# A change to a kernel

A Trainium2 kernel in raw Bass. Each change is traced through the code before it is run; then its result is given, and at the end why.

## The inputs

From the reference program:

~~~python
kernel_name = 'mk_gnn_preln_d2_gnn_r64_dba9a5'
~~~

The reference program's inputs, by name, type and shape:

~~~text
x: float32 [100000, 16]
src: int32 [50000]
dst: int32 [50000]
edge_attr_16: float32 [50000, 16]
edge_attr_8: float32 [50000, 8]
L0_gnn_W1: float32 [8, 64]
L0_gnn_b1: float32 [64]
L0_gnn_W2: float32 [64, 256]
L0_gnn_b2: float32 [256]
L0_gnn_root: float32 [16, 16]
L0_gnn_bias: float32 [16]
L0_gnn_ln_w: float32 [16]
L0_gnn_ln_b: float32 [16]
L1_gnn_W_msg: float32 [16, 256]
L1_gnn_b_msg: float32 [256]
L1_gnn_W_attn: float32 [16, 256]
L1_gnn_b_attn: float32 [256]
~~~

## The kernel

This version passes the check below. Parts that the changes do not touch are left out, as marked.

~~~python
from contextlib import ExitStack
import concourse.bass as bass
from concourse import mybir
F32 = mybir.dt.float32
I32 = mybir.dt.int32
BF16 = mybir.dt.bfloat16
ALU = mybir.AluOpType
ACT = mybir.ActivationFunctionType
X = mybir.AxisListType.X
N = 100000
E = 50000
C = 16
P = 125
T = E // P
CT = 8
CE = CT * P
NCH = T // CT
NP = N // P
NS = NP // NCH
W = C * C
HID = 64
K8 = 8
ENDS = 2 * T
EP = 100
EG = ENDS // EP
SPLITC = E // 8 // (NCH // 2)
NB = 10
NN = NP // NB
EPS = 1e-5
SKIP = float(1 << 20)
BIG = 3.0e38
LINKS1 = 52
STEPS = NCH * 4
class Chain:
    def __init__(self, sem):
        self.sem, self.count, self.loop = sem, 0, None
    def next(self):
        self.count += 1
        if self.loop is None:
            return self.count
        i, first, per = self.loop
        return i * per + (self.count - first * per)
    def enter(self, i, first, per):
        self.loop = (i, first, per)
        self.start = self.count
    def leave(self, times):
        per = self.loop[2]
        assert self.count - self.start == per, (self.count, self.start, per)
        self.count = self.start + times * per
        self.loop = None
def gnn_kernel(nc, x, src_cols, dst, dst_cols, ends, end_cols, ea16T, ea8T, W1, b1, W2, b2, root, bias, ln_w, ln_b,
               Wm, bm, Wa, ba, ident, fold, out, part=2):
    agg_tab = nc.dram_tensor("agg_tab", [N, C + 1], F32, kind="Internal").ap()
    ft_tab = nc.dram_tensor("ft_tab", [N, C], F32, kind="Internal").ap()
    x1_tab = nc.dram_tensor("x1_tab", [N, C], F32, kind="Internal").ap()
    stack_tab = nc.dram_tensor("stack_tab", [6 * C, E], BF16, kind="Internal").ap()
    flag_tab = nc.dram_tensor("flag_tab", [E], F32, kind="Internal").ap()
    with ExitStack() as ctx:
        def sb(name, shape, dt=F32):
            return ctx.enter_context(nc.sbuf_tensor(name, shape, dt))
        def sem(name):
            return ctx.enter_context(nc.semaphore(name))
        def sem2(name):
            return [sem(f"{name}_even"), sem(f"{name}_odd")]
        hb = sb("hb", [P, NP * C])
        ident_sb = sb("ident_sb", [128, 128])
# ... lines 67 to 82 left out
        live_e = sb("live_e", [128, ENDS])
        idx_e = sb("idx_e", [EP, EG], I32)
        bound0 = sb("bound0", [C + 1, ENDS])
        bound1 = sb("bound1", [128, 3, 2, ENDS])
        ARENA = 26000
        arena = sb("arena", [128, ARENA])
        place = [0]
        def carve(rows, cols, dt=F32):
            words = cols if dt != BF16 else cols // 2
            a = arena[0:rows, place[0]:place[0] + words]
            place[0] += words
            assert place[0] <= ARENA, place[0]
            return a if dt == F32 else a.bitcast(dt)
# ... lines 96 to 117 left out
        place[0] = 0
# ... lines 119 to 132 left out
        place[0] = base
# ... lines 134 to 140 left out
        place[0] = 0
        src1 = [carve(P, CT, I32) for _ in range(2)]
        rows1 = [carve(P, CT * C).rearrange("p (t c) -> p t c", c=C) for _ in range(2)]
        h1 = [carve(P, CT * C).rearrange("p (t c) -> p t c", c=C) for _ in range(2)]
        sq1 = carve(P, CT * C).rearrange("p (t c) -> p t c", c=C)
# ... lines 146 to 148 left out
        dsb = [carve(P, CE, I32) for _ in range(2)]
        dc1 = [carve(P, 2 * CT).rearrange("p (k t) -> p k t", k=2) for _ in range(2)]
        sc1 = [carve(P, CT, I32) for _ in range(2)]
        base1 = place[0]
        Sm = [carve(P, CT * P).rearrange("p (t e) -> p t e", t=CT) for _ in range(2)]
        Lm = [carve(P, CT * P).rearrange("p (t e) -> p t e", t=CT) for _ in range(2)]
        En = [carve(P, 4 * W).rearrange("p (t m w) -> p t m w", t=2, m=2) for _ in range(4)]
        Mx = [carve(128, 4 * P).rearrange("p (h e) -> p h e", h=2) for _ in range(2)]
        MT = [carve(P, 2 * W).rearrange("p (t w) -> p t w", t=2) for _ in range(2)]
        dd = [carve(P, 2 * W).rearrange("p (t w) -> p t w", t=2) for _ in range(2)]
        ex = [carve(P, 2 * W).rearrange("p (t w) -> p t w", t=2) for _ in range(2)]
        lnd = carve(P, 2 * W).rearrange("p (t w) -> p t w", t=2)
        Rd = [carve(P, 2 * W).rearrange("p (t w) -> p t w", t=2) for _ in range(2)]
        at = carve(P, 2 * W).rearrange("p (t w) -> p t w", t=2)
        wv = [carve(P, 2 * W).rearrange("p (t w) -> p t w", t=2) for _ in range(2)]
        vr = [carve(P, 2 * C).rearrange("p (t c) -> p t c", t=2) for _ in range(2)]
        fts = [carve(P, CT * C).rearrange("p (t c) -> p t c", t=CT) for _ in range(2)]
        top1, place[0] = place[0] - 2 * CT * C, base1
        bm_m, bm_x, bm_c, bm_w, bm_a, bm_r = (carve(128, 2 * ENDS).rearrange("p (h e) -> p h e", h=2) for _ in range(6))
        bm_nf, bm_sf = (carve(128, ENDS) for _ in range(2))
        end_ft = carve(EP, EG * C).rearrange("p (g c) -> p g c", g=EG)
        fin = [carve(P, NN * C) for _ in range(3)]
        assert place[0] <= top1
        bank = [ctx.enter_context(nc.psum_tensor(f"bank{i}", [128, 512], F32)) for i in range(8)]
        s_const = sem("s_const")
        s_dload = sem("s_dload")
# ... lines 175 to 216 left out
        l1_in = sem2("l1_in")
        l1_got = sem2("l1_got")
        l1_gate = sem("l1_gate")
        l1_ones = sem("l1_ones")
        l1_pre = sem("l1_pre")
        l1_A = sem("l1_A")
        l1_e = sem("l1_e")
        l1_T = sem("l1_T")
        l1_M = sem("l1_M")
        l1_MT = sem("l1_MT")
        l1_MTc = sem("l1_MTc")
        l1_B = sem("l1_B")
        l1_d = sem("l1_d")
        l1_ex = sem("l1_ex")
        l1_D = sem("l1_D")
        l1_ln = sem("l1_ln")
        l1_R = sem("l1_R")
        l1_w = sem("l1_w")
        l1_F = sem("l1_F")
        l1_Fc = sem("l1_Fc")
        l1_put = sem2("l1_put")
        b_d = sem("b_d")
        b_x = sem("b_x")
# ... lines 240 to 245 left out
        f_out = [sem(f"f_out{k}") for k in range(3)]
        def wait_pos(eng, s, value):
            if not (isinstance(value, int) and value <= 0):
                eng.wait_ge(s, value)
        def valid(i, k):
            return not isinstance(i, int) or 0 <= 8 * i + k < STEPS
        def run_slots(eng, slot):
            for k in range(8):
                slot(0, k)
            with eng.Fori(1, STEPS // 8) as i:
                for k in range(8):
                    slot(i, k)
            for k in range(4):
                slot(STEPS // 8, k)
        block = ctx.enter_context(nc.Block())
        def bcast_rows(ap, rows, cols):
            return ap.rearrange("(a n) -> a n", a=1).broadcast_to([rows, cols])
        x_part = x.rearrange("(p n) c -> p (n c)", p=P)
        @block.sync
        def _(sp):
# ... lines 266 to 288 left out
            def load(i, b):
                c = 2 * i + b
                if not (isinstance(i, int) and i == 0):
                    sp.wait_ge(l0_msg, c - 1)
                    sp.wait_ge(l0_seg, c - 1)
                sp.dma_start(src0[b], src_cols[:, bass.ds(c * CT, CT)]).then_inc(l0_in[b], 16)
                sp.dma_start(ea8[b], ea8T[:, bass.ds(c * CE, CE)]).then_inc(l0_in[b], 16)
                sp.dma_start(dstb[b], bcast_rows(dst[bass.ds(c * CE, CE)], P, CE)).then_inc(l0_in[b], 16)
                sp.dma_start(xin[b][:, CT:, :].rearrange("p t c -> p (t c)"),
                             x_part[:, bass.ds(c * NS * C, NS * C)]).then_inc(l0_in[b], 16)
                if b == 1:
                    if not (isinstance(i, int) and i == 0):
# ... lines 301 to 305 left out
            with sp.Fori(1, NCH // 2) as i:
                load(i, 0)
                load(i, 1)
            sp.wait_ge(l0_put[0], 128 * (NCH // 2))
            sp.wait_ge(l0_put[1], 128 * (NCH // 2))
            sp.wait_ge(l0_end, 16 * EG)
            sp.wait_ge(l0_rootc, NCH)
            sp.wait_ge(sp_out, 96 * (NCH // 2))
            for k in range(NB):
                if k >= 2:
# ... lines 316 to 322 left out
                return
            sp.wait_ge(n_x1, NB)
            sp.wait_ge(n_out, 16 * NB)
            def load1(i, b):
                c = 2 * i + b
                if not (isinstance(i, int) and i == 0):
                    sp.wait_ge(l1_F, 4 * (c - 1))
                sp.dma_start(src1[b], src_cols[:, bass.ds(c * CT, CT)]).then_inc(l1_in[b], 16)
                sp.dma_start(stk[b][0:6 * C, :], stack_tab[:, bass.ds(c * CE, CE)]).then_inc(l1_in[b], 16)
                sp.dma_start(flg[b], bcast_rows(flag_tab[bass.ds(c * CE, CE)], 128, CE)).then_inc(l1_in[b], 16)
                sp.dma_start(dsb[b], bcast_rows(dst[bass.ds(c * CE, CE)], P, CE)).then_inc(l1_in[b], 16)
            load1(0, 0)
            load1(0, 1)
            with sp.Fori(1, NCH // 2) as i:
                load1(i, 0)
                load1(i, 1)
            sp.wait_ge(l1_put[0], 128 * (NCH // 2))
            sp.wait_ge(l1_put[1], 128 * (NCH // 2))
            sp.wait_ge(b_put, 16 * EG)
            for k in range(NB + 2):
                if k < NB:
# ... lines 344 to 358 left out
            def gather(i, b):
                pool.wait_ge(l0_in[b], 64 * (i + 1))
                pool.sem_inc(l0_gate, 1)
                for t in range(CT):
                    pool.indirect_dma_start(out=xin[b][:, t, :], out_offset=None, in_=x,
                                            in_offset=bass.IndirectOffsetOnAxis(ap=src0[b][:, t:t + 1], axis=0)
                                            ).then_inc(l0_got[b], 16)
            def scatter(i, b):
                pool.wait_ge(l0_segc, 2 * i + b + 1)
                pool.sem_inc(l0_gate, 1)
                for t in range(CT):
                    pool.indirect_dma_start(out=agg_tab, out_offset=bass.IndirectOffsetOnAxis(ap=sc0[b][:, t:t + 1], axis=0),
                                            in_=segs[b][:, t, :], in_offset=None,
                                            bounds_check=N - 1, oob_is_err=False).then_inc(l0_put[b], 16)
# ... lines 373 to 395 left out
            def gather1(i, b):
                c = 2 * i + b
                pool.wait_ge(l1_in[b], 64 * (i + 1))
                if not (isinstance(i, int) and i == 0):
                    pool.wait_ge(l1_pre, c - 1)
                pool.sem_inc(l1_gate, 1)
                for t in range(CT):
                    pool.indirect_dma_start(out=rows1[b][:, t, :], out_offset=None, in_=x1_tab,
                                            in_offset=bass.IndirectOffsetOnAxis(ap=src1[b][:, t:t + 1], axis=0)
                                            ).then_inc(l1_got[b], 16)
            def scatter1(i, b):
                pool.wait_ge(l1_Fc, 2 * i + b + 1)
                pool.sem_inc(l1_gate, 1)
                for t in range(CT):
                    pool.indirect_dma_start(out=ft_tab, out_offset=bass.IndirectOffsetOnAxis(ap=sc1[b][:, t:t + 1], axis=0),
                                            in_=fts[b][:, t, :], in_offset=None,
                                            bounds_check=N - 1, oob_is_err=False).then_inc(l1_put[b], 16)
# ... lines 413 to 427 left out
        def _(pe):
            pe.wait_ge(s_const, 16 * 28)
            pe.wait_ge(s_ones, 1)
            def weights(i, b, s):
                c = 2 * i + b
                if not (isinstance(i, int) and i == 0 and b == 0 and s < 2):
                    pe.wait_ge(l0_prod, 4 * c + s - 1)
                for k in range(2):
                    t = 2 * s + k
                    ins = pe.matmul(bank[s % 2][0:P, k * W:(k + 1) * W], hid[b][:, t * P:(t + 1) * P], w2_sb[:, :],
                                    start=True, stop=True)
                ins.then_inc(l0_w, 1)
# ... lines 440 to 493 left out
            def edge_weights(i, k):
                b, s = (k % 8) // 4, k % 4
                n = 8 * i + k
                if s == 0:
                    if isinstance(i, int):
                        pe.wait_ge(l1_in[b], 64 * (n // 8 + 1))
                    else:
                        pe.wait_ge(l1_in[b], 64 * (i + k // 8 + 1))
                for t in range(2):
                    wait_pos(pe, l1_e, 2 * n + t - 1)
                    pe.matmul(bank[t][0:P, :], stk[b][:, (2 * s + t) * P:(2 * s + t + 1) * P], wstack[:, :],
                              start=True, stop=True).then_inc(l1_A, 1)
            def slot(i, k):
                if valid(i, k):
                    edge_weights(i, k)
                k -= 1
                if valid(i, k):
                    n = 8 * i + k
                    pe.wait_ge(l1_e, 2 * n + 2)
                    wait_pos(pe, l1_M, n)
                    for t in range(2):
                        for h in range(2):
                            ins = pe.transpose(bank[2][:, (2 * h + t) * P:(2 * h + t + 1) * P],
                                               En[k % 4][:, t, 1, h * 128:(h + 1) * 128], ident_sb[0:P, 0:P])
                    ins.then_inc(l1_T, 1)
                if valid(i, k - 1):
                    n, q, b, s = 8 * i + k - 1, (k - 1) % 2, ((k - 1) % 8) // 4, (k - 1) % 4
                    pe.wait_ge(l1_M, n + 1)
                    wait_pos(pe, l1_MTc, n)
                    for t in range(2):
                        for h in range(2):
                            ins = pe.transpose(bank[3][0:P, (2 * t + h) * 128:(2 * t + h + 1) * 128],
                                               Mx[q][:, h, t * P:(t + 1) * P], ident_sb[:, :])
                    ins.then_inc(l1_MT, 1)
                    pe.wait_ge(l1_MTc, n + 1)
                    wait_pos(pe, l1_d, n)
                    if s == 0:
                        wait_pos(pe, l1_Fc, (n // 4 if isinstance(n, int) else 2 * i + (k - 1) // 4) - 1)
                    for t in range(2):
                        tt = 2 * s + t
                        pe.matmul(bank[4][0:P, t * W:(t + 1) * W], Lm[b][:, tt, :], MT[q][:, t, :], start=True, stop=True)
                        for h in range(2):
                            ins = pe.matmul(bank[7][:, b * 96 + h * 16 + 2 * tt:b * 96 + h * 16 + 2 * tt + 2],
                                            MT[q][:, t, h * 128:(h + 1) * 128], Lm[b][:, tt, 0:P:P - 1],
                                            start=True, stop=True)
                    ins.then_inc(l1_B, 1)
                if valid(i, k - 2):
                    n, q, b, s = 8 * i + k - 2, k % 2, ((k - 2) % 8) // 4, (k - 2) % 4
                    pe.wait_ge(l1_ex, n + 1)
                    wait_pos(pe, l1_ln, n)
                    for t in range(2):
                        tt = 2 * s + t
                        pe.matmul(bank[5][0:P, t * W:(t + 1) * W], Sm[b][:, tt, :], ex[q][:, t, :], start=True, stop=True)
                        for h in range(2):
                            ins = pe.matmul(bank[7][:, b * 96 + 32 + h * 16 + 2 * tt:b * 96 + 32 + h * 16 + 2 * tt + 2],
                                            ex[q][:, t, h * 128:(h + 1) * 128], Sm[b][:, tt, 0:P:P - 1],
                                            start=True, stop=True)
                    ins.then_inc(l1_D, 1)
                if valid(i, k - 3):
                    n, q, b, s = 8 * i + k - 3, (k - 3) % 2, ((k - 3) % 8) // 4, (k - 3) % 4
                    pe.wait_ge(l1_w, n + 1)
                    for t in range(2):
                        tt = 2 * s + t
                        pe.matmul(bank[6][0:P, b * 128 + tt * C:b * 128 + (tt + 1) * C], Sm[b][:, tt, :], vr[q][:, t, :],
                                  start=True, stop=True)
                        for h in range(2):
                            ins = pe.matmul(bank[7][:, b * 96 + 64 + h * 16 + 2 * tt:b * 96 + 64 + h * 16 + 2 * tt + 2],
                                            wv[q][:, t, h * 128:(h + 1) * 128], Sm[b][:, tt, 0:P:P - 1],
                                            start=True, stop=True)
                    ins.then_inc(l1_F, 1)
            run_slots(pe, slot)
            pe.wait_ge(b_q, 1)
            for g in range(EG):
                for h in range(2):
                    ins = pe.matmul(bank[0][0:EP, g * C:(g + 1) * C], bm_a[:, h, g * EP:(g + 1) * EP], fold_sb[:, :],
# ... lines 569 to 571 left out
        def _(act):
# ... lines 573 to 589 left out
            def chunk(i, b):
# ... lines 591 to 602 left out
                nc.scalar.activation(hT, bank[4][:, 0:256].rearrange("p (g e) -> p g e", g=2)[:, :, 0:P],
                                     ACT.Copy).then_inc(l0_htc, 1)
                act.wait_ge(l0_root, c + 1)
                nc.scalar.activation(rr[:, bass.ds(c * NS * C, NS * C)], bank[5][0:P, 0:NS * C],
                                     ACT.Copy).then_inc(l0_rootc, 1)
                act.wait_ge(l0_seg, c + 1)
                if not (isinstance(i, int) and i == 0):
                    act.wait_ge(l0_put[b], 128 * i)
                nc.scalar.activation(bound0[:, bass.ds(c * 2 * CT, 2 * CT)], bank[7][0:C + 1, 0:2 * CT], ACT.Copy)
                nc.scalar.activation(segs[b].rearrange("p t c -> p (t c)"), bank[6][0:P, 0:CT * (C + 1)],
                                     ACT.Copy).then_inc(l0_segc, 1)
                if b == 1:
                    act.wait_ge(sp_done, i + 1)
                    for j, k in enumerate((0, 0, 1, 1, 0, 2)):
                        act.dma_start(stack_tab[j * C:(j + 1) * C, :].rearrange("c (b n) -> (c b) n", b=8)
                                      [:, bass.ds(i * SPLITC, SPLITC)], spb[:, k, :]).then_inc(sp_out, 16)
            chunk(0, 0)
            chunk(0, 1)
# ... lines 621 to 624 left out
            nc.scalar.activation(end_seg.rearrange("p g c -> p (g c)"), bank[6][0:EP, 0:EG * (C + 1)],
                                 ACT.Copy).then_inc(l0_runc, 1)
            for k in range(NB):
                act.wait_ge(n_sq, k + 1)
# ... lines 629 to 641 left out
                act.wait_ge(n_out, 16 * (NB + 1))
            if part == 1:
                return
            def slot(i, k):
                if valid(i, k - 1):
                    n, q = 8 * i + k - 1, (k - 1) % 2
                    act.wait_ge(l1_MT, n + 1)
                    wait_pos(act, l1_B, n - 1)
                    nc.scalar.activation(MT[q], bank[3][0:P, :].rearrange("p (t w) -> p t w", t=2),
                                         ACT.Copy).then_inc(l1_MTc, 1)
                if valid(i, k - 2):
                    n, q = 8 * i + k - 2, k % 2
                    act.wait_ge(l1_d, n + 1)
                    wait_pos(act, l1_w, n - 1)
                    nc.scalar.activation(ex[q], dd[q], ACT.Exp).then_inc(l1_ex, 1)
                    act.wait_ge(l1_D, n + 1)
                    nc.scalar.activation(lnd, bank[5][0:P, :].rearrange("p (t w) -> p t w", t=2),
                                         ACT.Ln).then_inc(l1_ln, 1)
                    act.wait_ge(l1_ln, n + 1)
                    nc.scalar.activation(Rd[q], lnd, ACT.Exp, scale=-1.0).then_inc(l1_R, 1)
                if valid(i, k - 3) and (k - 3) % 4 == 3:
                    b = ((k - 3) % 8) // 4
                    c = 2 * i + (k - 3) // 4
                    act.wait_ge(l1_F, 4 * c + 4)
                    wait_pos(act, l1_put[b], 128 * (i + (k - 3) // 8))
                    nc.scalar.activation(bound1[:, :, :, bass.ds(c * 2 * CT, 2 * CT)],
                                         bank[7][:, b * 96:(b + 1) * 96].rearrange("p (m h e) -> p m h e", m=3, h=2),
                                         ACT.Copy)
                    nc.scalar.activation(fts[b].rearrange("p t c -> p (t c)"), bank[6][0:P, b * 128:(b + 1) * 128],
                                         ACT.Copy).then_inc(l1_Fc, 1)
            run_slots(act, slot)
            act.wait_ge(b_d, 1)
            nc.scalar.activation(bm_c[:, :, :], bm_c[:, :, :], ACT.Exp).then_inc(b_x, 1)
            nc.scalar.activation(bm_w[:, :, :], bm_w[:, :, :], ACT.Exp).then_inc(b_x, 1)
            act.wait_ge(b_f, 1)
            nc.scalar.activation(end_ft.rearrange("p g c -> p (g c)"), bank[0][0:EP, 0:EG * C],
                                 ACT.Copy).then_inc(b_fc, 1)
        @block.vector
        def _(dve):
            ch = Chain(s_dve)
            V = nc.vector
            def link(ins):
                ins.then_inc(s_dve, 1)
                dve.wait_ge(s_dve, ch.next())
            def rstd(y, v, t, total):
                link(V.tensor_scalar(v, total, 1.0 / C, EPS, ALU.mult, ALU.add))
                link(V.tensor_scalar(y.bitcast(I32), v.bitcast(I32), -0.5, 1597463007.0, ALU.mult, ALU.add))
                for _ in range(3):
                    link(V.scalar_tensor_tensor(t, y, -0.5, v, ALU.mult, ALU.mult))
                    link(V.tensor_tensor(t, t, y, ALU.mult))
                    link(V.scalar_tensor_tensor(y, t, 1.5, y, ALU.add, ALU.mult))
            def wide(a, rows):
                return a.rearrange("p (n a) -> p n a", a=1).broadcast_to([P, rows, C])
# ... lines 695 to 733 left out
            R = CT + NS
            def layernorm(xi, b_c):
                tot, v, y, t = (st[:, k, :] for k in range(4))
                link(V.tensor_reduce(tot, xi, X, ALU.add))
                link(V.tensor_scalar(tot, tot, -1.0 / C, None, ALU.mult))
                link(V.tensor_tensor(xi, xi, wide(tot, R), ALU.add))
                link(V.tensor_tensor(sq, xi, xi, ALU.mult))
                link(V.tensor_reduce(tot, sq, X, ALU.add))
                rstd(y, v, t, tot)
                link(V.tensor_tensor(sq, xi, wide(y, R), ALU.mult))
# ... lines 744 to 789 left out
            ch.leave(NCH // 2 - 1)
            dve.wait_ge(l0_segc, NCH)
            link(V.tensor_tensor(bound0[:, :], bound0[:, :], live_e[0:C + 1, :], ALU.mult))
            V.tensor_tensor_scan(bound0[:, :], same_e[0:C + 1, :], bound0[:, :], 0.0, ALU.mult, ALU.add
                                 ).then_inc(l0_run, 1)
            for k in range(NB):
# ... lines 796 to 804 left out
                link(V.tensor_scalar(tot, tot, -1.0 / C, None, ALU.mult))
                V.tensor_tensor(nt, nt, wide(tot, NN), ALU.add).then_inc(n_sq, 1)
                dve.wait_ge(n_sqd, k + 1)
                link(V.tensor_reduce(tot, nq, X, ALU.add))
# ... lines 809 to 814 left out
                V.tensor_tensor(z, nt, hb[:, k * NN * C:(k + 1) * NN * C].rearrange("p (n c) -> p n c", c=C),
                                ALU.add).then_inc(n_z, 1)
                dve.wait_ge(n_z, k + 1)
            if part == 1:
# ... lines 819 to 823 left out
            def prelude(i, b):
                c = 2 * i + b
                xi = rows1[b]
                dve.wait_ge(l1_got[b], 128 * (i + 1))
                tot, v, y, t = (st1[:, j, :] for j in range(4))
                link(V.tensor_reduce(tot, xi, X, ALU.add))
                link(V.tensor_scalar(tot, tot, -1.0 / C, None, ALU.mult))
                link(V.tensor_tensor(xi, xi, wide(tot, CT), ALU.add))
                link(V.tensor_tensor(sq1, xi, xi, ALU.mult))
                link(V.tensor_reduce(tot, sq1, X, ALU.add))
                rstd(y, v, t, tot)
                link(V.tensor_tensor(sq1, xi, wide(y, CT), ALU.mult))
                V.tensor_scalar(h1[b], sq1, 0.0, None, ALU.max)
                link(V.tensor_copy(dc1[b], col_f[:, bass.ds(c, 1), :, :].rearrange("p a k t -> p (a k) t")))
                wait_pos(dve, l1_F, 4 * (c - 1))
                wait_pos(dve, l1_put[b], 128 * i)
                V.tensor_copy(sc1[b], col_i[:, bass.ds(c, 1), :].rearrange("p a t -> p (a t)"))
                for t in range(CT):
                    d = dsb[b][:, t * P:(t + 1) * P]
                    V.tensor_scalar(Sm[b][:, t, :], d, dc1[b][:, 0, t:t + 1], None, ALU.is_equal)
                    ins = V.tensor_scalar(Lm[b][:, t, :], d, dc1[b][:, 0, t:t + 1], dc1[b][:, 1, t:t + 1],
                                          ALU.is_equal, ALU.mult)
                ins.then_inc(l1_pre, 1)
                dve.wait_ge(l1_pre, c + 1)
            def slot(i, k):
                if valid(i, k) and k % 4 == 0:
                    if isinstance(i, int):
                        prelude((2 * i + k // 4) // 2, k // 4)
                    else:
                        prelude(i, k // 4)
                if valid(i, k):
                    n, b, s = 8 * i + k, k // 4, k % 4
                    for t in range(2):
                        dve.wait_ge(l1_A, 2 * n + t + 1)
                        V.tensor_tensor(En[k % 4][:, t, :, :].rearrange("p m (i o) -> p m i o", o=C),
                                        bank[t][0:P, :].rearrange("p (m i o) -> p m i o", m=2, o=C),
                                        h1[b][:, 2 * s + t, :].rearrange("p (m i o) -> p m i o", m=1, o=1)
                                        .broadcast_to([P, 2, C, C]), ALU.mult).then_inc(l1_e, 1)
                if valid(i, k - 1):
                    n, b, s, q = 8 * i + k - 1, ((k - 1) % 8) // 4, (k - 1) % 4, (k - 1) % 2
                    dve.wait_ge(l1_T, n + 1)
                    wait_pos(dve, l1_MT, n - 1)
                    for h in range(2):
                        ins = V.tensor_tensor_scan(Mx[q][:, h, :], flg[b][:, 2 * s * P:(2 * s + 2) * P],
                                                   bank[2][:, h * 2 * P:(h + 1) * 2 * P], 0.0, ALU.min, ALU.max)
                    ins.then_inc(l1_M, 1)
                if valid(i, k - 2):
                    n, q = 8 * i + k - 2, k % 2
                    dve.wait_ge(l1_B, n + 1)
                    wait_pos(dve, l1_ex, n - 1)
                    V.tensor_tensor(dd[q], En[(k - 2) % 4][:, :, 1, :],
                                    bank[4][0:P, :].rearrange("p (t w) -> p t w", t=2), ALU.subtract).then_inc(l1_d, 1)
                if valid(i, k - 3):
                    n, q = 8 * i + k - 3, (k - 3) % 2
                    dve.wait_ge(l1_R, n + 1)
                    wait_pos(dve, l1_F, n - 1)
                    link(V.tensor_tensor(at, ex[q], Rd[q], ALU.mult))
                    link(V.tensor_tensor(wv[q], at, En[(k - 3) % 4][:, :, 0, :], ALU.mult))
                    V.tensor_reduce(vr[q], wv[q].rearrange("p t (i o) -> p t o i", i=C), X, ALU.add).then_inc(l1_w, 1)
            for k in range(8):
                slot(0, k)
            with dve.Fori(1, STEPS // 8) as i:
                ch.enter(i, 1, LINKS1)
                for k in range(8):
                    slot(i, k)
            ch.leave(STEPS // 8 - 1)
            for k in range(4):
                slot(STEPS // 8, k)
            dve.wait_ge(l1_Fc, NCH)
            V.tensor_scalar(bm_nf, live_e[:, :], 2.0, -1.0, ALU.mult, ALU.add)
            link(V.tensor_scalar(bm_sf, same_e[:, :], 2.0, -1.0, ALU.mult, ALU.add))
# ... lines 895 to 914 left out
            for k in range(NB):
                dve.wait_ge(f_in[k % 3], 16 * (k // 3 + 1))
                V.tensor_tensor(fin[k % 3], fin[k % 3], hb[:, k * NN * C:(k + 1) * NN * C], ALU.add).then_inc(f_sum, 1)
_OUTS = [((N, C), 'float32')]
PART = 2
def kernel(**inputs):
# ... lines 921 to 928 left out
    sent = {
# ... lines 930 to 937 left out
        "fold": _np.tile(_np.eye(C, dtype=_np.float32), (8, 1)),
    }
    arrays, args = {}, []
    for name, value in sent.items():
        value = _np.ascontiguousarray(value)
        arrays[f"in_{name}_dram"] = value
        args.append(nc.dram_tensor(f"in_{name}_dram", value.shape, _mybir.dt.from_np(value.dtype),
                                   kind="ExternalInput").ap())
    for i, (shape, dtype) in enumerate(_OUTS):
        args.append(nc.dram_tensor(f"out_{i}_dram", shape, _mybir.dt.from_np(_np.dtype(dtype)),
# ... lines 948 to 952 left out
~~~

## The check

Each version is built for the chip and then run in the instruction-level simulator with its race detector on. The run must end, and the outputs must be finite and agree with the reference within bounds. A version can fail by a data race, a semaphore race, a deadlock, NaN or inf, wrong values, a read of memory that it has not written, or a refusal by the build. The simulator fills memory that was never written with NaN and refuses most reads of bytes that still belong to an earlier tile.

## Change 1, to the kernel above

~~~diff
--- before.py
+++ after.py
@@ -55,6 +55,7 @@
     x1_tab = nc.dram_tensor("x1_tab", [N, C], F32, kind="Internal").ap()
     stack_tab = nc.dram_tensor("stack_tab", [6 * C, E], BF16, kind="Internal").ap()
     flag_tab = nc.dram_tensor("flag_tab", [E], F32, kind="Internal").ap()
+    row_tab = nc.dram_tensor("row_tab", [4, T, 2, W], F32, kind="Internal").ap()
     with ExitStack() as ctx:
         def sb(name, shape, dt=F32):
             return ctx.enter_context(nc.sbuf_tensor(name, shape, dt))
@@ -83,8 +84,7 @@
         live_e = sb("live_e", [128, ENDS])
         idx_e = sb("idx_e", [EP, EG], I32)
         bound0 = sb("bound0", [C + 1, ENDS])
-        bound1 = sb("bound1", [128, 3, 2, ENDS])
-        ARENA = 26000
+        ARENA = 27400
         arena = sb("arena", [128, ARENA])
         place = [0]
         def carve(rows, cols, dt=F32):
@@ -152,23 +152,30 @@
         base1 = place[0]
         Sm = [carve(P, CT * P).rearrange("p (t e) -> p t e", t=CT) for _ in range(2)]
         Lm = [carve(P, CT * P).rearrange("p (t e) -> p t e", t=CT) for _ in range(2)]
-        En = [carve(P, 4 * W).rearrange("p (t m w) -> p t m w", t=2, m=2) for _ in range(4)]
+        En = [carve(P, 4 * W).rearrange("p (t m w) -> p t m w", t=2, m=2) for _ in range(8)]
         Mx = [carve(128, 4 * P).rearrange("p (h e) -> p h e", h=2) for _ in range(2)]
         MT = [carve(P, 2 * W).rearrange("p (t w) -> p t w", t=2) for _ in range(2)]
         dd = [carve(P, 2 * W).rearrange("p (t w) -> p t w", t=2) for _ in range(2)]
         ex = [carve(P, 2 * W).rearrange("p (t w) -> p t w", t=2) for _ in range(2)]
-        lnd = carve(P, 2 * W).rearrange("p (t w) -> p t w", t=2)
+        lnd = [carve(P, 2 * W).rearrange("p (t w) -> p t w", t=2) for _ in range(2)]
         Rd = [carve(P, 2 * W).rearrange("p (t w) -> p t w", t=2) for _ in range(2)]
         at = carve(P, 2 * W).rearrange("p (t w) -> p t w", t=2)
         wv = [carve(P, 2 * W).rearrange("p (t w) -> p t w", t=2) for _ in range(2)]
+        arow = [carve(2, 2 * W) for _ in range(2)]
         vr = [carve(P, 2 * C).rearrange("p (t c) -> p t c", t=2) for _ in range(2)]
         fts = [carve(P, CT * C).rearrange("p (t c) -> p t c", t=CT) for _ in range(2)]
         top1, place[0] = place[0] - 2 * CT * C, base1
-        bm_m, bm_x, bm_c, bm_w, bm_a, bm_r = (carve(128, 2 * ENDS).rearrange("p (h e) -> p h e", h=2) for _ in range(6))
+        rows4 = [carve(EP, EG * W).rearrange("p (g w) -> p g w", g=EG) for _ in range(4)]
+        bound1 = carve(128, 6 * ENDS).rearrange("p (m h e) -> p m h e", m=3, h=2)
+        bm_r = carve(128, 2 * ENDS).rearrange("p (h e) -> p h e", h=2)
         bm_nf, bm_sf = (carve(128, ENDS) for _ in range(2))
         end_ft = carve(EP, EG * C).rearrange("p (g c) -> p g c", g=EG)
+        assert place[0] <= top1
+        place[0] = base1
+        bm_m, bm_x, bm_c, bm_w, bm_a = (carve(128, 2 * ENDS).rearrange("p (h e) -> p h e", h=2) for _ in range(5))
+        assert place[0] <= base1 + 4 * EG * W
+        place[0] = base1
         fin = [carve(P, NN * C) for _ in range(3)]
-        assert place[0] <= top1
         bank = [ctx.enter_context(nc.psum_tensor(f"bank{i}", [128, 512], F32)) for i in range(8)]
         s_const = sem("s_const")
         s_dload = sem("s_dload")
@@ -233,6 +240,16 @@
         l1_R = sem("l1_R")
         l1_w = sem("l1_w")
         l1_F = sem("l1_F")
+        l1_S = sem("l1_S")
+        l1_L = sem("l1_L")
+        l1_ac = sem("l1_ac")
+        l1_rowd = sem2("l1_rowd")
+        l1_rowl = sem2("l1_rowl")
+        l1_rowa = sem2("l1_rowa")
+        b_in = sem("b_in")
+        b_row = sem("b_row")
+        b_T = sem("b_T")
+        b_Tc = sem("b_Tc")
         l1_Fc = sem("l1_Fc")
         l1_put = sem2("l1_put")
         b_d = sem("b_d")
@@ -249,14 +266,23 @@
                 eng.wait_ge(s, value)
         def valid(i, k):
             return not isinstance(i, int) or 0 <= 8 * i + k < STEPS
-        def run_slots(eng, slot):
+        def run_slots(eng, slot, chain=None, links=0):
+            turns = STEPS // 8
             for k in range(8):
                 slot(0, k)
-            with eng.Fori(1, STEPS // 8) as i:
+            with eng.Fori(1, turns - 1) as i:
+                if chain:
+                    chain.enter(i, 1, links)
                 for k in range(8):
                     slot(i, k)
-            for k in range(4):
-                slot(STEPS // 8, k)
+            if chain:
+                chain.leave(turns - 2)
+            for k in range(8):
+                slot(turns - 1, k)
+            for k in range(5):
+                slot(turns, k)
+        def both(a):
+            return a.rearrange("p (t w) -> p t w", t=2)
         block = ctx.enter_context(nc.Block())
         def bcast_rows(ap, rows, cols):
             return ap.rearrange("(a n) -> a n", a=1).broadcast_to([rows, cols])
@@ -323,19 +349,42 @@
                 return
             sp.wait_ge(n_x1, NB)
             sp.wait_ge(n_out, 16 * NB)
-            def load1(i, b):
-                c = 2 * i + b
-                if not (isinstance(i, int) and i == 0):
-                    sp.wait_ge(l1_F, 4 * (c - 1))
+            def load1(i, k):
+                c, b = 2 * i + k // 4, (k % 8) // 4
+                wait_pos(sp, l1_A, 8 * (c - 1))
+                wait_pos(sp, l1_M, 4 * (c - 1))
                 sp.dma_start(src1[b], src_cols[:, bass.ds(c * CT, CT)]).then_inc(l1_in[b], 16)
                 sp.dma_start(stk[b][0:6 * C, :], stack_tab[:, bass.ds(c * CE, CE)]).then_inc(l1_in[b], 16)
                 sp.dma_start(flg[b], bcast_rows(flag_tab[bass.ds(c * CE, CE)], 128, CE)).then_inc(l1_in[b], 16)
                 sp.dma_start(dsb[b], bcast_rows(dst[bass.ds(c * CE, CE)], P, CE)).then_inc(l1_in[b], 16)
+            def rows_of(m, i, k):
+                return row_tab[m, bass.ds(16 * i + 2 * k, 2), :, :].rearrange("t q w -> q t w")
+            def slot(i, k):
+                if k % 4 == 1 and valid(i, k + 3):
+                    load1(i, k + 3)
+                if valid(i, k - 3):
+                    n, q = 8 * i + k - 3, (k - 3) % 2
+                    sp.wait_ge(l1_d, n + 1)
+                    sp.dma_start(rows_of(0, i, k - 3), En[(k - 3) % 8][0:P:P - 1, :, 1, :]).then_inc(l1_rowd[q], 16)
+                    sp.dma_start(rows_of(1, i, k - 3), dd[q][0:P:P - 1, :, :]).then_inc(l1_rowd[q], 16)
+                if valid(i, k - 4):
+                    n, q = 8 * i + k - 4, k % 2
+                    sp.wait_ge(l1_ln, n + 1)
+                    sp.dma_start(rows_of(2, i, k - 4), lnd[q][0:P:P - 1, :, :]).then_inc(l1_rowl[q], 16)
+                if valid(i, k - 5):
+                    n, q = 8 * i + k - 5, (k - 5) % 2
+                    sp.wait_ge(l1_ac, n + 1)
+                    sp.dma_start(rows_of(3, i, k - 5), both(arow[q])).then_inc(l1_rowa[q], 16)
             load1(0, 0)
-            load1(0, 1)
-            with sp.Fori(1, NCH // 2) as i:
-                load1(i, 0)
-                load1(i, 1)
+            run_slots(sp, slot)
+            for q in range(2):
+                sp.wait_ge(l1_rowd[q], 16 * STEPS)
+                sp.wait_ge(l1_rowl[q], 8 * STEPS)
+                sp.wait_ge(l1_rowa[q], 8 * STEPS)
+            sp.wait_ge(l1_F, STEPS)
+            for m in range(4):
+                sp.dma_start(rows4[m], row_tab[m, :, :, :].rearrange("t q w -> (t q) w")
+                             .rearrange("(g p) w -> p g w", p=EP)).then_inc(b_in, 16)
             sp.wait_ge(l1_put[0], 128 * (NCH // 2))
             sp.wait_ge(l1_put[1], 128 * (NCH // 2))
             sp.wait_ge(b_put, 16 * EG)
@@ -506,18 +555,25 @@
             def slot(i, k):
                 if valid(i, k):
                     edge_weights(i, k)
-                k -= 1
-                if valid(i, k):
-                    n = 8 * i + k
+                if valid(i, k - 4):
+                    n, q, b, s = 8 * i + k - 4, k % 2, ((k - 4) % 8) // 4, k % 4
+                    pe.wait_ge(l1_ex, n + 1)
+                    wait_pos(pe, l1_ln, n)
+                    for t in range(2):
+                        ins = pe.matmul(bank[5][0:P, t * W:(t + 1) * W], Sm[b][:, 2 * s + t, :], ex[q][:, t, :],
+                                        start=True, stop=True)
+                    ins.then_inc(l1_D, 1)
+                if valid(i, k - 1):
+                    n = 8 * i + k - 1
                     pe.wait_ge(l1_e, 2 * n + 2)
                     wait_pos(pe, l1_M, n)
                     for t in range(2):
                         for h in range(2):
                             ins = pe.transpose(bank[2][:, (2 * h + t) * P:(2 * h + t + 1) * P],
-                                               En[k % 4][:, t, 1, h * 128:(h + 1) * 128], ident_sb[0:P, 0:P])
+                                               En[(k - 1) % 8][:, t, 1, h * 128:(h + 1) * 128], ident_sb[0:P, 0:P])
                     ins.then_inc(l1_T, 1)
-                if valid(i, k - 1):
-                    n, q, b, s = 8 * i + k - 1, (k - 1) % 2, ((k - 1) % 8) // 4, (k - 1) % 4
+                if valid(i, k - 2):
+                    n, q = 8 * i + k - 2, k % 2
                     pe.wait_ge(l1_M, n + 1)
                     wait_pos(pe, l1_MTc, n)
                     for t in range(2):
@@ -525,43 +581,40 @@
                             ins = pe.transpose(bank[3][0:P, (2 * t + h) * 128:(2 * t + h + 1) * 128],
                                                Mx[q][:, h, t * P:(t + 1) * P], ident_sb[:, :])
                     ins.then_inc(l1_MT, 1)
-                    pe.wait_ge(l1_MTc, n + 1)
-                    wait_pos(pe, l1_d, n)
+                if valid(i, k - 5):
+                    n, q, b, s = 8 * i + k - 5, (k - 5) % 2, ((k - 5) % 8) // 4, (k - 5) % 4
+                    pe.wait_ge(l1_w, n + 1)
+                    wait_pos(pe, l1_ac, n)
                     if s == 0:
-                        wait_pos(pe, l1_Fc, (n // 4 if isinstance(n, int) else 2 * i + (k - 1) // 4) - 1)
-                    for t in range(2):
-                        tt = 2 * s + t
-                        pe.matmul(bank[4][0:P, t * W:(t + 1) * W], Lm[b][:, tt, :], MT[q][:, t, :], start=True, stop=True)
-                        for h in range(2):
-                            ins = pe.matmul(bank[7][:, b * 96 + h * 16 + 2 * tt:b * 96 + h * 16 + 2 * tt + 2],
-                                            MT[q][:, t, h * 128:(h + 1) * 128], Lm[b][:, tt, 0:P:P - 1],
-                                            start=True, stop=True)
-                    ins.then_inc(l1_B, 1)
-                if valid(i, k - 2):
-                    n, q, b, s = 8 * i + k - 2, k % 2, ((k - 2) % 8) // 4, (k - 2) % 4
-                    pe.wait_ge(l1_ex, n + 1)
-                    wait_pos(pe, l1_ln, n)
-                    for t in range(2):
-                        tt = 2 * s + t
-                        pe.matmul(bank[5][0:P, t * W:(t + 1) * W], Sm[b][:, tt, :], ex[q][:, t, :], start=True, stop=True)
-                        for h in range(2):
-                            ins = pe.matmul(bank[7][:, b * 96 + 32 + h * 16 + 2 * tt:b * 96 + 32 + h * 16 + 2 * tt + 2],
-                                            ex[q][:, t, h * 128:(h + 1) * 128], Sm[b][:, tt, 0:P:P - 1],
-                                            start=True, stop=True)
-                    ins.then_inc(l1_D, 1)
-                if valid(i, k - 3):
-                    n, q, b, s = 8 * i + k - 3, (k - 3) % 2, ((k - 3) % 8) // 4, (k - 3) % 4
-                    pe.wait_ge(l1_w, n + 1)
+                        wait_pos(pe, l1_Fc, 2 * i + (k - 5) // 4 - 1)
                     for t in range(2):
                         tt = 2 * s + t
                         pe.matmul(bank[6][0:P, b * 128 + tt * C:b * 128 + (tt + 1) * C], Sm[b][:, tt, :], vr[q][:, t, :],
                                   start=True, stop=True)
-                        for h in range(2):
-                            ins = pe.matmul(bank[7][:, b * 96 + 64 + h * 16 + 2 * tt:b * 96 + 64 + h * 16 + 2 * tt + 2],
-                                            wv[q][:, t, h * 128:(h + 1) * 128], Sm[b][:, tt, 0:P:P - 1],
-                                            start=True, stop=True)
+                        ins = pe.matmul(bank[7][0:2, t * W:(t + 1) * W], Sm[b][:, tt, 0:P:P - 1], wv[q][:, t, :],
+                                        start=True, stop=True)
                     ins.then_inc(l1_F, 1)
+                if valid(i, k - 2):
+                    n, q, b, s = 8 * i + k - 2, k % 2, ((k - 2) % 8) // 4, (k - 2) % 4
+                    pe.wait_ge(l1_MTc, n + 1)
+                    wait_pos(pe, l1_d, n)
+                    if s == 0:
+                        pe.wait_ge(l1_L, 2 * i + (k - 2) // 4 + 1)
+                    for t in range(2):
+                        ins = pe.matmul(bank[4][0:P, t * W:(t + 1) * W], Lm[b][:, 2 * s + t, :], MT[q][:, t, :],
+                                        start=True, stop=True)
+                    ins.then_inc(l1_B, 1)
             run_slots(pe, slot)
+            pe.wait_ge(b_row, 2)
+            pe.wait_ge(l1_Fc, NCH)
+            for j in range(12):
+                m, h, r = j // 4, j // 2 % 2, j % 2
+                if j >= 8:
+                    pe.wait_ge(b_Tc, j - 7)
+                for g in range(4):
+                    ins = pe.transpose(bank[j % 8][:, g * EP:(g + 1) * EP],
+                                       rows4[(0, 2, 3)[m]][:, 4 * r + g, h * 128:(h + 1) * 128], ident_sb[0:EP, 0:EP])
+                ins.then_inc(b_T, 1)
             pe.wait_ge(b_q, 1)
             for g in range(EG):
                 for h in range(2):
@@ -642,34 +695,54 @@
                 act.wait_ge(n_out, 16 * (NB + 1))
             if part == 1:
                 return
+            act.preload_act_table_set("natural_log_exp_and_others")
             def slot(i, k):
-                if valid(i, k - 1):
-                    n, q = 8 * i + k - 1, (k - 1) % 2
+                if k == 0:
+                    act.preload_act_table_set("natural_log_exp_and_others")
+                if valid(i, k - 4):
+                    n, q = 8 * i + k - 4, k % 2
+                    act.wait_ge(l1_D, n + 1)
+                    wait_pos(act, l1_rowl[q], 8 * (n - k % 2))
+                    wait_pos(act, l1_w, n - 1)
+                    nc.scalar.activation(lnd[q], both(bank[5][0:P, :]), ACT.Ln).then_inc(l1_ln, 1)
+                    act.wait_ge(l1_ln, n + 1)
+                    nc.scalar.activation(Rd[q], lnd[q], ACT.Exp, scale=-1.0).then_inc(l1_R, 1)
+                if valid(i, k - 2):
+                    n, q = 8 * i + k - 2, k % 2
                     act.wait_ge(l1_MT, n + 1)
                     wait_pos(act, l1_B, n - 1)
-                    nc.scalar.activation(MT[q], bank[3][0:P, :].rearrange("p (t w) -> p t w", t=2),
-                                         ACT.Copy).then_inc(l1_MTc, 1)
+                    nc.scalar.activation(MT[q], both(bank[3][0:P, :]), ACT.Copy).then_inc(l1_MTc, 1)
+                if k % 4 == 1 and valid(i, k - 1):
+                    b, c = (k % 8) // 4, 2 * i + k // 4
+                    act.wait_ge(l1_S, c + 1)
+                    wait_pos(act, l1_B, 4 * (c - 1))
+                    for t in range(CT):
+                        ins = nc.scalar.activation(Lm[b][:, t, :], Sm[b][:, t, :], ACT.Copy,
+                                                   scale=dc1[b][:, 1, t:t + 1])
+                    ins.then_inc(l1_L, 1)
+                if valid(i, k - 5):
+                    n, q = 8 * i + k - 5, (k - 5) % 2
+                    act.wait_ge(l1_F, n + 1)
+                    wait_pos(act, l1_rowa[q], 8 * (n - (k - 5) % 2))
+                    nc.scalar.activation(arow[q], bank[7][0:2, :], ACT.Copy).then_inc(l1_ac, 1)
+                    if (k - 5) % 4 == 3:
+                        b, c = ((k - 5) % 8) // 4, 2 * i + (k - 5) // 4
+                        wait_pos(act, l1_put[b], 128 * (i + (k - 5) // 8))
+                        nc.scalar.activation(fts[b].rearrange("p t c -> p (t c)"), bank[6][0:P, b * 128:(b + 1) * 128],
+                                             ACT.Copy).then_inc(l1_Fc, 1)
                 if valid(i, k - 2):
                     n, q = 8 * i + k - 2, k % 2
                     act.wait_ge(l1_d, n + 1)
                     wait_pos(act, l1_w, n - 1)
                     nc.scalar.activation(ex[q], dd[q], ACT.Exp).then_inc(l1_ex, 1)
-                    act.wait_ge(l1_D, n + 1)
-                    nc.scalar.activation(lnd, bank[5][0:P, :].rearrange("p (t w) -> p t w", t=2),
-                                         ACT.Ln).then_inc(l1_ln, 1)
-                    act.wait_ge(l1_ln, n + 1)
-                    nc.scalar.activation(Rd[q], lnd, ACT.Exp, scale=-1.0).then_inc(l1_R, 1)
-                if valid(i, k - 3) and (k - 3) % 4 == 3:
-                    b = ((k - 3) % 8) // 4
-                    c = 2 * i + (k - 3) // 4
-                    act.wait_ge(l1_F, 4 * c + 4)
-                    wait_pos(act, l1_put[b], 128 * (i + (k - 3) // 8))
-                    nc.scalar.activation(bound1[:, :, :, bass.ds(c * 2 * CT, 2 * CT)],
-                                         bank[7][:, b * 96:(b + 1) * 96].rearrange("p (m h e) -> p m h e", m=3, h=2),
-                                         ACT.Copy)
-                    nc.scalar.activation(fts[b].rearrange("p t c -> p (t c)"), bank[6][0:P, b * 128:(b + 1) * 128],
-                                         ACT.Copy).then_inc(l1_Fc, 1)
             run_slots(act, slot)
+            act.wait_ge(b_in, 64)
+            nc.scalar.activation(rows4[2], rows4[2], ACT.Exp).then_inc(b_row, 1)
+            for j in range(12):
+                m, h, r = j // 4, j // 2 % 2, j % 2
+                act.wait_ge(b_T, j + 1)
+                nc.scalar.activation(bound1[:, m, h, r * 4 * EP:(r + 1) * 4 * EP], bank[j % 8][:, 0:4 * EP],
+                                     ACT.Copy).then_inc(b_Tc, 1)
             act.wait_ge(b_d, 1)
             nc.scalar.activation(bm_c[:, :, :], bm_c[:, :, :], ACT.Exp).then_inc(b_x, 1)
             nc.scalar.activation(bm_w[:, :, :], bm_w[:, :, :], ACT.Exp).then_inc(b_x, 1)
@@ -833,32 +906,31 @@
                 link(V.tensor_reduce(tot, sq1, X, ALU.add))
                 rstd(y, v, t, tot)
                 link(V.tensor_tensor(sq1, xi, wide(y, CT), ALU.mult))
-                V.tensor_scalar(h1[b], sq1, 0.0, None, ALU.max)
+                wait_pos(dve, l1_L, c - 1)
+                V.tensor_scalar(h1[b], sq1, 0.0, None, ALU.max).then_inc(l1_pre, 1)
                 link(V.tensor_copy(dc1[b], col_f[:, bass.ds(c, 1), :, :].rearrange("p a k t -> p (a k) t")))
+            def same_segment(i, b):
+                c = 2 * i + b
                 wait_pos(dve, l1_F, 4 * (c - 1))
                 wait_pos(dve, l1_put[b], 128 * i)
                 V.tensor_copy(sc1[b], col_i[:, bass.ds(c, 1), :].rearrange("p a t -> p (a t)"))
-                for t in range(CT):
-                    d = dsb[b][:, t * P:(t + 1) * P]
-                    V.tensor_scalar(Sm[b][:, t, :], d, dc1[b][:, 0, t:t + 1], None, ALU.is_equal)
-                    ins = V.tensor_scalar(Lm[b][:, t, :], d, dc1[b][:, 0, t:t + 1], dc1[b][:, 1, t:t + 1],
-                                          ALU.is_equal, ALU.mult)
-                ins.then_inc(l1_pre, 1)
-                dve.wait_ge(l1_pre, c + 1)
+                V.tensor_tensor(Sm[b], dsb[b].rearrange("p (t e) -> p t e", e=P),
+                                dc1[b][:, 0, :].rearrange("p (t a) -> p t a", a=1).broadcast_to([P, CT, P]),
+                                ALU.is_equal).then_inc(l1_S, 1)
             def slot(i, k):
                 if valid(i, k) and k % 4 == 0:
-                    if isinstance(i, int):
-                        prelude((2 * i + k // 4) // 2, k // 4)
-                    else:
-                        prelude(i, k // 4)
+                    prelude(i, k // 4)
                 if valid(i, k):
                     n, b, s = 8 * i + k, k // 4, k % 4
+                    wait_pos(dve, l1_rowd[k % 2], 16 * (n - 6 - k % 2))
                     for t in range(2):
                         dve.wait_ge(l1_A, 2 * n + t + 1)
-                        V.tensor_tensor(En[k % 4][:, t, :, :].rearrange("p m (i o) -> p m i o", o=C),
+                        V.tensor_tensor(En[k % 8][:, t, :, :].rearrange("p m (i o) -> p m i o", o=C),
                                         bank[t][0:P, :].rearrange("p (m i o) -> p m i o", m=2, o=C),
                                         h1[b][:, 2 * s + t, :].rearrange("p (m i o) -> p m i o", m=1, o=1)
                                         .broadcast_to([P, 2, C, C]), ALU.mult).then_inc(l1_e, 1)
+                if valid(i, k) and k % 4 == 1:
+                    same_segment(i, k // 4)
                 if valid(i, k - 1):
                     n, b, s, q = 8 * i + k - 1, ((k - 1) % 8) // 4, (k - 1) % 4, (k - 1) % 2
                     dve.wait_ge(l1_T, n + 1)
@@ -867,28 +939,24 @@
                         ins = V.tensor_tensor_scan(Mx[q][:, h, :], flg[b][:, 2 * s * P:(2 * s + 2) * P],
                                                    bank[2][:, h * 2 * P:(h + 1) * 2 * P], 0.0, ALU.min, ALU.max)
                     ins.then_inc(l1_M, 1)
+                if valid(i, k - 4):
+                    n, q = 8 * i + k - 4, k % 2
+                    dve.wait_ge(l1_R, n + 1)
+                    wait_pos(dve, l1_F, n - 1)
+                    link(V.tensor_tensor(at, ex[q], Rd[q], ALU.mult))
+                    link(V.tensor_tensor(wv[q], at, En[(k - 4) % 8][:, :, 0, :], ALU.mult))
+                    V.tensor_reduce(vr[q], wv[q].rearrange("p t (i o) -> p t o i", i=C), X, ALU.add).then_inc(l1_w, 1)
                 if valid(i, k - 2):
                     n, q = 8 * i + k - 2, k % 2
                     dve.wait_ge(l1_B, n + 1)
                     wait_pos(dve, l1_ex, n - 1)
-                    V.tensor_tensor(dd[q], En[(k - 2) % 4][:, :, 1, :],
-                                    bank[4][0:P, :].rearrange("p (t w) -> p t w", t=2), ALU.subtract).then_inc(l1_d, 1)
-                if valid(i, k - 3):
-                    n, q = 8 * i + k - 3, (k - 3) % 2
-                    dve.wait_ge(l1_R, n + 1)
-                    wait_pos(dve, l1_F, n - 1)
-                    link(V.tensor_tensor(at, ex[q], Rd[q], ALU.mult))
-                    link(V.tensor_tensor(wv[q], at, En[(k - 3) % 4][:, :, 0, :], ALU.mult))
-                    V.tensor_reduce(vr[q], wv[q].rearrange("p t (i o) -> p t o i", i=C), X, ALU.add).then_inc(l1_w, 1)
-            for k in range(8):
-                slot(0, k)
-            with dve.Fori(1, STEPS // 8) as i:
-                ch.enter(i, 1, LINKS1)
-                for k in range(8):
-                    slot(i, k)
-            ch.leave(STEPS // 8 - 1)
-            for k in range(4):
-                slot(STEPS // 8, k)
+                    wait_pos(dve, l1_rowd[q], 16 * (n - k % 2))
+                    V.tensor_tensor(dd[q], En[(k - 2) % 8][:, :, 1, :], both(bank[4][0:P, :]),
+                                    ALU.subtract).then_inc(l1_d, 1)
+            run_slots(dve, slot, ch, LINKS1)
+            dve.wait_ge(b_in, 64)
+            V.tensor_tensor(rows4[0], rows4[0], rows4[1], ALU.subtract).then_inc(b_row, 1)
+            dve.wait_ge(b_Tc, 12)
             dve.wait_ge(l1_Fc, NCH)
             V.tensor_scalar(bm_nf, live_e[:, :], 2.0, -1.0, ALU.mult, ALU.add)
             link(V.tensor_scalar(bm_sf, same_e[:, :], 2.0, -1.0, ALU.mult, ALU.add))
~~~

### Trace

1. Hunks in order.
- `row_tab` [4,400,2,256] is added in DRAM; `bound1` moves into the arena, and ARENA becomes 27400.
- `En` goes from 4 to 8 slots, `lnd` to 2, and `arow` x2 is new. `rows4`, `bound1`, `bm_*` and `fin` are overlaid from `base1`.
- Semaphores l1_S, l1_L, l1_ac, l1_rowd/rowl/rowa and b_in/b_row/b_T/b_Tc are added.
- `run_slots` is peeled at turn 24 and ends with five slots.
- SP loads earlier and writes boundary rows.
- PE moves D first and F before B. Boundary matmuls become `bank[7][0:2]`, and 12 groups of four tail transposes are added.
- ACT builds `Lm`, copies `arow`, and moves ex last.
- DVE splits the prelude, and w precedes d.

2. Loop bounds. STEPS=200 and turns=25. Slots run as turn 0, `Fori(1, 24)` (23 turns), turn 24, then `slot(25, 0..4)`. The deepest stage is k-5, and slot(25,4) gives n=199. The chain leaves with `turns - 2` = 23, which agrees. Links per body: the prelude has 5+11+1+1=18, twice is 36, plus 2x8=16, total 52=LINKS1.

3. Space. `src1`..`sc1` add up to about 5736 words with the unseen st1/stk/flg inferred from their uses. After `base1`: 4000+8192+1000+1024+1024+1024+1024+1024+512+1024+1024+64+256=21192. The sum, 26928, is below 27400. SBUF as a whole falls by 4800-1400 words. Overlays: `rows4` 8192, bound1 to 12992, bm_r to 14592, nf/sf to 16192, end_ft to 16320, below top1=20936. The five `bm_*` take 8000 <= 8192.

4. SP loads. At k=1 chunk 2i+1 is loaded, at k=5 chunk 2i+2. At i=24, k=5, `valid(24,8)` is false, so chunk 49 is the last. Is each buffer free? `l1_A >= 8(c-1)` covers `stk` of c-2. `l1_M >= 4(c-1)` covers `flg`, and also `dsb`, because DVE (strict FIFO) issued `same_segment(c-2)` before those scans. `src1` is covered because the prelude waited `l1_got`.

5. Row DMA counts. Each step adds 32 to `l1_rowd[q]`. Before dd of step n the wait is 16(n-q): n=2 gives 32, n=199 gives 3168=99x32. Could increments of a later DMA fill the count, the hazard the Trainium skill's DMA page describes for shared semaphores? The DMA of step n is issued only after `l1_d` n+1, which follows that full wait, so only one same-parity pair is in flight. The En wait 16(n-6-q) asks for step n-8, already observed by the dd wait of n-6. `l1_rowl` and `l1_rowa` use 8(n-q), 16 per step, and hold likewise. Totals 3200, 1600 and 1600 match the tail waits.

6. New split of Sm and Lm. `same_segment` waits `l1_F` 4(c-1) and puts 128i, then writes Sm and increments `l1_S`. ACT waits `l1_S` c+1 and `l1_B` 4(c-1), writes Lm and increments `l1_L`. PE waits `l1_L` c+1 before the first B. Is `dc1` overwritten while ACT still scales by it? `wait_pos(dve, l1_L, c - 1)` covers chunk c-2. `h1` lost its direct wait, but the linked copy behind it on the FIFO engine is waited for, and that covers h1 as well.

7. Deadlock at slot j. PE does A(j), D(j-4), T(j-1), MT(j-2), F(j-5), B(j-2). ACT does ln/R(j-4), MTc(j-2), Lm, ac(j-5), ex(j-2). DVE does e(j), S, M(j-1), w(j-4), d(j-2).
- D needs ex(j-4) from slot j-2; R needs D; w needs R; F needs w(j-5) and ac(j-6); B needs MTc(j-2), which needs MT; d needs B; ex needs d.
- At j=4c+1, S needs puts of c-2, which need Fc at ACT slot 4c. Up to the copy, that slot needs only DVE slots up to 4c-1. The Pool driver lines are left out; either order of gather c and scatter c-2 works.
- SP slot j waits d(j-3), ln(j-4), ac(j-5), while DVE's dd(j-2) needs the row DMA of j-4 from SP slot j-1. No cycle is found.

8. Buffer reuse. ex: ACT waits w n-1. lnd/Rd: w n-1, plus rowl. MT: B n-1. Mx: MT n-1. wv/vr: F n-1. Bank 7: PE waits `l1_ac` n. Banks 0 to 5 keep waits on their single reader.

9. Bank 6. PE writes half b of chunk c after Fc >= c-1, so can it run beside the ACT copy of chunk c-1? Formerly the `l1_MTc` wait for step 4c+2 stood before F(4c), and that MTc followed the copy on ACT. Now F(4c) waits only w(4c), `l1_ac` 4c and Fc >= c-1, and the ac increment precedes the fts copy. PE slot 4c+5 puts A, D, T and MT before F, none needing work after the copy. So no semaphore orders a PE write of columns 0..127 against an ACT read of columns 128..255, same bank and quadrants. The bytes are disjoint.

10. Does the overlap occur in time? The PSUM page says different addresses in one bank and quadrant do collide. ACT's copy starts straight after `l1_ac`, its put count already satisfied by DVE's `same_segment`, and covers only 128 elements per lane. After F(4c-1), PE must still do B(4c+2), A, D, eight transposes and further waits before F(4c). The accesses stay apart under ordinary timing. It remains a residual risk if the detector demands a proven order per bank.

11. Tail. SP waits every row DMA and `l1_F` 200 before loading `rows4` over Sm, Lm and En, so all their readers are finished. b_in=64. ACT exps rows4[2], DVE forms rows4[0]-rows4[1], and PE waits `b_row` 2 and `l1_Fc` 50. Transpose j goes to bank j%8, and j>=8 waits `b_Tc` j-7. A [100,128] input gives [128,100], so four take 400 fp32 columns <= 512. DVE waits `b_Tc` 12 before `bm_*` overwrites rows4. `fin` overlays bm, and the final loads follow `b_put`; their own lines are left out.

12. Values. En-(En-m)=m up to rounding, exp(ln D)=D, and the Sm boundary product is the old one transposed. Row 2*tile+side matches the old column index, and r, g, h cover 800 columns by 256 features. Partitions 0 and 124 are picked by a DMA with a dim-0 step, and the shape [2,2,256] agrees on both sides. PE's strided stationary slice is in the free dimension.

13. Weighing. No byte-level overlap, cycle, bad count or unwritten read was found. The open point is bank 6 in steps 9 and 10. The riskiest new access is the row DMA out of `dd` and `En`, closed by `wait_pos(dve, l1_rowd[q], 16 * (n - k % 2))`. The forecast is a pass, with a data race by bank conflict as the alternative.

Verdict before the run: it passes the check (chance of passing: 74 in 100).

### Result

The version failed with a data race.

~~~text
PsumBankConflict: PSUM bank conflict (core 0): PE WRITE(bank6) and the earlier Activation READ(bank6) both use PSUM bank 6, partitions 0-31, and nothing orders them: the earlier instruction is Activation instruction #1931 and engine PE is only synchronized with Activation instructions through #1930.
Prior Instruction I-2992 : ACT Activation wait:S[l1_put_even]>=3072 out=[dt.float32@arena_set+26672:[[27400, 125], [1, 128]]] in=[dt.float32@bank6_set:[[512, 125], [1, 128]], 0, 1, 0] func=ActivationFunctionType.Copy  update:S[l1_Fc]++1
Current Instruction I-2220 :  PE Matmult wait:S[l1_Fc]>=48 out=[dt.float32@bank6_set+128:[[512, 125], [1, 16]]] in=[dt.float32@arena_set+26608:[[27400, 125], [1, 16]], dt.float32@arena_set+6736:[[27400, 125], [1, 125]]] start_tensor_calc=True stop_tensor_calc=True tile_size=(128, 128) tile_position=(0, 0) 
~~~

## Trying a fix

Step 9 found this fault. Activation #1931 is the `fts` copy of chunk 48 (bank 6 column 0, `l1_put_even` 3072); the matmul at column 128 opens chunk 49 and waits `l1_Fc` only for 48. It must wait for 49, as `l1_ac` precedes the copy.

~~~diff
--- before.py
+++ after.py
@@ -587,5 +587,5 @@
                     wait_pos(pe, l1_ac, n)
                     if s == 0:
-                        wait_pos(pe, l1_Fc, 2 * i + (k - 5) // 4 - 1)
+                        wait_pos(pe, l1_Fc, 2 * i + (k - 5) // 4)
                     for t in range(2):
                         tt = 2 * s + t
~~~

F(4c) now waits for the copy of chunk c-1, so every bank 6 write follows the last read. The new risk is a cycle, but that copy stands in ACT slot 4c+4 and needs PE only through F(4c-1), one slot earlier; chunk 0 skips the wait. The tail after chunk 49 has not been reached yet and may hide another fault, though its counts and overlays agree in the recount. A pass is likely. Chance of passing: 86 in 100.

The patched version passed the check.

The pass bears out the order for bank 6, and the check found no later fault; the patched version was not run on a chip. The patch cures the fault; F(4c), and what PE issues after it, now waits for the previous chunk's copy. "It must wait for 49" is too strong: placing the `fts` copy before the `arow` copy on ACT would also let `l1_ac` order the pair, untried.

## Why change 1 failed

The rule, in the message and on the Trainium skill's PSUM page, goes by bank and quadrant: two engines there need an order even at disjoint columns. Before the change, `l1_MTc` for step 4c+2 gave it. A chip would be exposed too: an overlap raises `PSUM_COLLISION` and can corrupt the read, but whether these accesses overlap in time there was not run.

The trace in hindsight. Step 9 found the pair and said that "no semaphore orders" it. Step 10 then set this aside because "The accesses stay apart under ordinary timing" and called it a residual risk, although the check fails a version for a data race, and the message counts two accesses to one PSUM bank that "nothing orders" as one.

The timing argument was also miscounted for the drain. For c = 49, F(196) runs in `slot(25, 1)`. There `valid(25, 1)` and `valid(25, 0)` are false, so the A matmuls and the four T transposes are absent. Only D(197) and the four transposes of MT(199) stand before F in that slot, not "A, D, eight transposes".

For c = 49 every wait before F(196) is met by ACT work that precedes the copy of chunk 48: `l1_Fc` 48, `l1_ac` 196, and what D(197), MT(199) and w(196) need.

For earlier chunks the printed lines do not settle step 9's claim. T(4c+4) needs the prelude of chunk c+1 and so its gather, and the left-out Pool driver may put that gather behind the scatter of chunk c-1, which waits for the copy. Chunk 49 has no such later gather.

Step 13 carried the timing argument of step 10 into its forecast of a pass.

To carry over. When stages are reordered around a PSUM bank that two engines use, check that waits, direct or through other engines, order each engine's accesses against the other's in the same bank and quadrant, in the drain as well as in the loop. Do not accept distance in time, or disjoint columns, in place of that order.
